# Hand-synchronised raw Bass kernel for four layers of group norm, attention-modulated 3x3 convolution and residual, two images resident in SBUF

A Trainium2 kernel in raw Bass, reviewed for correctness before it was run.

## The reference

~~~python
import numpy as np
import jax
import jax.numpy as jnp
def _softmax(x, axis=-1):
    return jax.nn.softmax(x, axis=axis)
def _gelu(x):
    return jax.nn.gelu(x, approximate=True)
def _silu(x):
    return jax.nn.silu(x)
def _sigmoid(x):
    return jax.nn.sigmoid(x)
def _layernorm(x, axis=-1, eps=1e-5):
    m = jnp.mean(x, axis=axis, keepdims=True)
    v = jnp.var(x, axis=axis, keepdims=True)
    return (x - m) / jnp.sqrt(v + eps)
def _scatter_add(tgt, idx, src, axis=0):
    return tgt.at[idx].add(src)
def _segment_sum(src, seg, n):
    return jax.ops.segment_sum(src, seg, n)
kernel_name = 'mk_conv_preact_d4_conv_nchw16_536d5a'
def setup_inputs(seed: int = 0):
    np.random.seed(seed)
    _w = jnp.asarray
    def _rec_inputs():
        import jax
        import jax.numpy as jnp
        _gk = jax.random.key(seed)
        x = -9.26e-05 + 0.9999 * jax.random.normal(jax.random.fold_in(_gk, 1), (16, 16, 384, 384), jnp.float32)
        return x
    x = _rec_inputs()
    def _L0_conv_setup():
        import jax, jax.numpy as jnp
        import numpy as np
        B, CIN, COUT, K, H, W_SP = (16, 16, 16, 3, 384, 384)
        key = jax.random.key(seed)
        k1, k2 = jax.random.split(key)
        x = jax.random.normal(k1, (B, CIN, H, W_SP), dtype=jnp.float32)
        W = jax.random.normal(k2, (COUT, CIN, K, K), dtype=jnp.float32) * 0.05
        return {'x': x, 'W': W}
    _L0_conv_all = _L0_conv_setup()
    _L0_conv_in = {k: v for k, v in _L0_conv_all.items() if k in ('W', )}
    del _L0_conv_all
    def _L1_conv_setup():
        import jax, jax.numpy as jnp
        import numpy as np
        B, CIN, COUT, K, H, W_SP = (16, 16, 16, 3, 384, 384)
        key = jax.random.key(seed)
        k1, k2 = jax.random.split(key)
        x = jax.random.normal(k1, (B, CIN, H, W_SP), dtype=jnp.float32)
        W = jax.random.normal(k2, (COUT, CIN, K, K), dtype=jnp.float32) * 0.05
        return {'x': x, 'W': W}
    _L1_conv_all = _L1_conv_setup()
    _L1_conv_in = {k: v for k, v in _L1_conv_all.items() if k in ('W', )}
    del _L1_conv_all
    def _L2_conv_setup():
        import jax, jax.numpy as jnp
        import numpy as np
        B, CIN, COUT, K, H, W_SP = (16, 16, 16, 3, 384, 384)
        key = jax.random.key(seed)
        k1, k2 = jax.random.split(key)
        x = jax.random.normal(k1, (B, CIN, H, W_SP), dtype=jnp.float32)
        W = jax.random.normal(k2, (COUT, CIN, K, K), dtype=jnp.float32) * 0.05
        return {'x': x, 'W': W}
    _L2_conv_all = _L2_conv_setup()
    _L2_conv_in = {k: v for k, v in _L2_conv_all.items() if k in ('W', )}
    del _L2_conv_all
    def _L3_conv_setup():
        import jax, jax.numpy as jnp
        import numpy as np
        B, CIN, COUT, K, H, W_SP = (16, 16, 16, 3, 384, 384)
        key = jax.random.key(seed)
        k1, k2 = jax.random.split(key)
        x = jax.random.normal(k1, (B, CIN, H, W_SP), dtype=jnp.float32)
        W = jax.random.normal(k2, (COUT, CIN, K, K), dtype=jnp.float32) * 0.05
        return {'x': x, 'W': W}
    _L3_conv_all = _L3_conv_setup()
    _L3_conv_in = {k: v for k, v in _L3_conv_all.items() if k in ('W', )}
    del _L3_conv_all
    return {
        "x": x,
        "L0_conv_W": _L0_conv_in["W"],
        "L1_conv_W": _L1_conv_in["W"],
        "L2_conv_W": _L2_conv_in["W"],
        "L3_conv_W": _L3_conv_in["W"],
    }
def reference(x, L0_conv_W, L1_conv_W, L2_conv_W, L3_conv_W):
    import jax
    import jax.numpy as jnp
    def _L0_conv_ref(x, W):
        import jax, jax.numpy as jnp
        import numpy as np
        B, CIN, COUT, K, H, W_SP = (16, 16, 16, 3, 384, 384)
        b, cin, h, w = x.shape
        cout, _, kh, kw = W.shape
        mask = (x >= 0).astype(x.dtype)
        att = mask.reshape(b, cin, kh, h // kh, kw, w // kw).mean(axis=(3, 5))
        att = att.reshape(b, cin, kh * kw)
        att = kh * kw * jax.nn.softmax(att, axis=2) - 1.0
        att = 1.0 + jax.nn.sigmoid(att).reshape(b, cin, kh, kw)
        wmod = W[None, :, :, :, :] * att[:, None, :, :, :]
        def conv_one(xi, wi):
            return jax.lax.conv_general_dilated(xi[None], wi, window_strides=(1, 1), padding=[(1, 1), (1, 1)], dimension_numbers=('NCHW', 'OIHW', 'NCHW'))[0]
        y = jax.vmap(conv_one)(x, wmod)
        return y
    def _L1_conv_ref(x, W):
        import jax, jax.numpy as jnp
        import numpy as np
        B, CIN, COUT, K, H, W_SP = (16, 16, 16, 3, 384, 384)
        b, cin, h, w = x.shape
        cout, _, kh, kw = W.shape
        mask = (x >= 0).astype(x.dtype)
        att = mask.reshape(b, cin, kh, h // kh, kw, w // kw).mean(axis=(3, 5))
        att = att.reshape(b, cin, kh * kw)
        att = kh * kw * jax.nn.softmax(att, axis=2) - 1.0
        att = 1.0 + jax.nn.sigmoid(att).reshape(b, cin, kh, kw)
        wmod = W[None, :, :, :, :] * att[:, None, :, :, :]
        def conv_one(xi, wi):
            return jax.lax.conv_general_dilated(xi[None], wi, window_strides=(1, 1), padding=[(1, 1), (1, 1)], dimension_numbers=('NCHW', 'OIHW', 'NCHW'))[0]
        y = jax.vmap(conv_one)(x, wmod)
        return y
    def _L2_conv_ref(x, W):
        import jax, jax.numpy as jnp
        import numpy as np
        B, CIN, COUT, K, H, W_SP = (16, 16, 16, 3, 384, 384)
        b, cin, h, w = x.shape
        cout, _, kh, kw = W.shape
        mask = (x >= 0).astype(x.dtype)
        att = mask.reshape(b, cin, kh, h // kh, kw, w // kw).mean(axis=(3, 5))
        att = att.reshape(b, cin, kh * kw)
        att = kh * kw * jax.nn.softmax(att, axis=2) - 1.0
        att = 1.0 + jax.nn.sigmoid(att).reshape(b, cin, kh, kw)
        wmod = W[None, :, :, :, :] * att[:, None, :, :, :]
        def conv_one(xi, wi):
            return jax.lax.conv_general_dilated(xi[None], wi, window_strides=(1, 1), padding=[(1, 1), (1, 1)], dimension_numbers=('NCHW', 'OIHW', 'NCHW'))[0]
        y = jax.vmap(conv_one)(x, wmod)
        return y
    def _L3_conv_ref(x, W):
        import jax, jax.numpy as jnp
        import numpy as np
        B, CIN, COUT, K, H, W_SP = (16, 16, 16, 3, 384, 384)
        b, cin, h, w = x.shape
        cout, _, kh, kw = W.shape
        mask = (x >= 0).astype(x.dtype)
        att = mask.reshape(b, cin, kh, h // kh, kw, w // kw).mean(axis=(3, 5))
        att = att.reshape(b, cin, kh * kw)
        att = kh * kw * jax.nn.softmax(att, axis=2) - 1.0
        att = 1.0 + jax.nn.sigmoid(att).reshape(b, cin, kh, kw)
        wmod = W[None, :, :, :, :] * att[:, None, :, :, :]
        def conv_one(xi, wi):
            return jax.lax.conv_general_dilated(xi[None], wi, window_strides=(1, 1), padding=[(1, 1), (1, 1)], dimension_numbers=('NCHW', 'OIHW', 'NCHW'))[0]
        y = jax.vmap(conv_one)(x, wmod)
        return y
    def _gn(v, G=8, eps=1e-5):
        B_, C_, H_, W_ = v.shape
        g = v.reshape(B_, G, C_ // G, H_, W_)
        m = jnp.mean(g, axis=(2, 3, 4), keepdims=True)
        s = jnp.var(g, axis=(2, 3, 4), keepdims=True)
        return ((g - m) / jnp.sqrt(s + eps)).reshape(v.shape)
    def _ln_c(v, eps=1e-6):
        m = jnp.mean(v, axis=1, keepdims=True)
        s = jnp.var(v, axis=1, keepdims=True)
        return (v - m) / jnp.sqrt(s + eps)
    def _ln_t(v, eps=1e-5):
        m = jnp.mean(v, axis=-1, keepdims=True)
        s = jnp.var(v, axis=-1, keepdims=True)
        return (v - m) / jnp.sqrt(s + eps)
    def _to_tokens(v):
        B_, C_, H_, W_ = v.shape
        return v.reshape(B_, C_, H_ * W_).transpose(0, 2, 1)
    def _from_tokens(t, like):
        B_, C_, H_, W_ = like.shape
        return t.transpose(0, 2, 1).reshape(B_, C_, H_, W_)
    x = x + _L0_conv_ref(_gn(x), L0_conv_W)
    x = x + _L1_conv_ref(_gn(x), L1_conv_W)
    x = x + _L2_conv_ref(_gn(x), L2_conv_W)
    x = x + _L3_conv_ref(_gn(x), L3_conv_W)
    return x
_drawn_inputs = setup_inputs
def setup_inputs(seed=0):
    import zlib
    import numpy as np
    out = dict(_drawn_inputs(seed))
    spreads = {}
    factors = {}
    for name, (base, spread) in spreads.items():
        noise = np.random.default_rng([zlib.crc32(name.encode()), seed]).standard_normal(out[name].shape)
        drawn = base * np.exp(spread * noise) if base else spread * noise
        out[name] = jnp.asarray(drawn.astype(out[name].dtype))
    for name, factor in factors.items():
        out[name] = (out[name] * factor).astype(out[name].dtype)
    return out
~~~

## The kernel

A first version; none has passed the check yet.

The kernel keeps two fp32 images in SBUF and alternates between them: while one image is convolved chunk by chunk, the mean, variance and region counts of the other are gathered for its next layer. Each 8-row block becomes a 128-partition operand, split into fp16 high and low parts. Dense matmuls cover the rows inside a block, and small 96-row border matmuls add the rows from neighbouring blocks, which DMAs place in a halo ring. Weights are modulated on GpSimd, and finished images are stored while the next pair is loaded behind them. All ordering is by explicit semaphores over static and dynamic loops.

~~~python
from contextlib import ExitStack
import concourse.bass as bass
from concourse import mybir
F32 = mybir.dt.float32
F16 = mybir.dt.float16
U8 = mybir.dt.uint8
ALU = mybir.AluOpType
ACT = mybir.ActivationFunctionType
AX = mybir.AxisListType
P = 128
B, C, H, W = 16, 16, 384, 384
L = 4
KK = 3
BR = P // C
NB = H // BR
TY = 4
NC = NB // TY
CH = TY * W
RING = 4
WP = W + 2
HS = BR * C * KK
GROUP = 2
GN = GROUP * H * W
AN = (H // KK) * (W // KK)
NR = KK * KK
EPS = 1e-5
WSCALE = 64.0
SMALL = 384
ROWS = []
for t in range(TY):
    inner = [(1, 2), (3, 4), (5, 6)]
    inner.insert(t, (0, 7))
    ROWS.append([r for pair in inner for r in pair])
NMASK = KK * TY * BR
CONSTS = 2 * P + NMASK + 2
MEAN_INCS = 2
PREP_INCS = 10
SCALE_INCS = 2
SPREAD_INCS = 5
WEIGHT_INCS = 2 * TY + 2
HALO_DMAS = 16
CHUNK_DMAS = 16
class Schedule:
    def __init__(self, mean_after, stats_after, counts, variances, splits):
        self.mean_after = mean_after
        self.stats_after = stats_after
        self.counts = counts
        self.variances = variances
        self.splits = splits
RESIDENT = Schedule(
    0, 8,
    {0: [0], 1: [1], 2: [2], 3: [3], 4: [4], 5: [5], 6: [6, 7], 7: [8]},
    {s: [2 * s - 2, 2 * s - 1] for s in range(1, 7)},
    {s: [s + RING] for s in range(NC)},
)
ARRIVING = Schedule(
    2, 9,
    {2: [0], 3: [1], 4: [2], 5: [3], 6: [4, 5], 7: [6, 7], 8: [8]},
    {3: [0, 1], 4: [2, 3], 5: [4, 5], 6: [6, 7], 7: [8, 9], 8: [10, 11]},
    {**{s: [s + RING] for s in range(NC - RING)}, 8: [], 9: [12, 13], 10: [14], 11: [15]},
)
SUM_LAG = 3
def build(nc, x_in, dense_in, border_in, const_in, out):
    with ExitStack() as ctx:
        def sb(name, shape, dt):
            return ctx.enter_context(nc.sbuf_tensor(name, shape, dt))
        def sem(name):
            return ctx.enter_context(nc.semaphore(name))
        img = [sb(f"image{p}", [P, NC * CH], F32) for p in range(2)]
        split = sb("split", [P, 2, RING * TY, WP], F16)
        halo = sb("halo", [96, RING * TY, WP], F16)
        normed = sb("normed", [P, CH], F32)
        wdense = [sb(f"wdense{p}", [P, 2, TY, HS], F16) for p in range(2)]
        wborder = [sb(f"wborder{p}", [96, KK * 2 * C], F16) for p in range(2)]
        dense = sb("dense", [P, TY, HS], F32)
        border = sb("border", [96, KK * 2 * C], F32)
        const = sb("const", [P, CONSTS], F32)
        zeros = sb("zeros", [C, 2 * WP], F16)
        over = sb("over", [P, TY * TY * (W // KK)], U8)
        sums = [sb(f"sums{p}", [P, NC], F32) for p in range(2)]
        squares = sb("squares", [P, NC], F32)
        counts = sb("counts", [P, NR], F32)
        mean = sb("mean", [P, 1], F32)
        negmean = sb("negmean", [P, 1], F32)
        stats = sb("stats", [P, NC + NR], F32)
        var = sb("var", [P, 1], F32)
        vareps = sb("vareps", [P, 1], F32)
        scale = [sb(f"scale{p}", [P, 1], F32) for p in range(2)]
        shift = [sb(f"shift{p}", [P, 1], F32) for p in range(2)]
        top = sb("top", [P, 1], F32)
        att = [sb(f"att{i}", [P, NR], F32) for i in range(6)]
        esum = sb("esum", [P, 1], F32)
        erec = sb("erec", [P, 1], F32)
        spread = [sb(f"spread{i}", [P, TY, KK, BR], F32) for i in range(3)]
        ps = ctx.enter_context(nc.psum_tensor("ps", [P, 2, TY, 512], F32))
        group_m = const[:, 0:P]
        channel_m = const[:, P:2 * P]
        mask = const[:, 2 * P:2 * P + NMASK].rearrange("p (k t s) -> p k t s", k=KK, t=TY)
        neghalf = const[:, 2 * P + NMASK:2 * P + NMASK + 1]
        one = const[:, 2 * P + NMASK + 1:2 * P + NMASK + 2]
        const_loaded = sem("const_loaded")
        zeroed = sem("zeroed")
        loaded = [sem(f"loaded{i}") for i in range(4)]
        stored = [sem(f"stored{i}") for i in range(4)]
        fresh_summed = sem("fresh_summed")
        conv_done = sem("conv_done")
        banks_free = sem("banks_free")
        normed_done = sem("normed_done")
        high_done = sem("high_done")
        low_done = sem("low_done")
        halo_done = [sem(f"halo_done{i}") for i in range(RING)]
        mean_psum = sem("mean_psum")
        mean_ready = sem("mean_ready")
        counted = sem("counted")
        squared = sem("squared")
        stats_psum = sem("stats_psum")
        prep = sem("prep")
        scale_ready = sem("scale_ready")
        exps = sem("exps")
        spreaded = sem("spreaded")
        dense_loaded = sem("dense_loaded")
        modulated = sem("modulated")
        weights_ready = sem("weights_ready")
        def chunk(p, c):
            return img[p][:, c * CH:(c + 1) * CH]
        def rows4(ap):
            return ap.rearrange("p (b w) -> p b w", w=W)
        def ring_rows(part, slot):
            return split[:, part, slot * TY:(slot + 1) * TY, 1:1 + W]
        block = ctx.enter_context(nc.Block())
        @block.sync
        def _(sp):
            def transfer(p, c, image, store):
                for t in range(TY):
                    for q in range(BR // 2):
                        a, b = ROWS[t][2 * q], ROWS[t][2 * q + 1]
                        row = (c * TY + t) * BR
                        tensor = out if store else x_in
                        dram = tensor[bass.ds(image, 1), :, row + a:row + b + 1:b - a, :].rearrange("i c s w -> (i c) s w")
                        sram = img[p][32 * q:32 * q + 32, c * CH + t * W:c * CH + (t + 1) * W]
                        if store:
                            sp.dma_start(dram, sram).then_inc(stored[c % 4], 16)
                        else:
                            sp.dma_start(sram, dram).then_inc(loaded[c % 4], 16)
            def store(p, c, pair, number):
                sp.wait_ge(banks_free, number + 3)
                transfer(p, c, 2 * pair + p, True)
            def load(p, c, pair):
                sp.wait_ge(stored[c % 4], 16 * CHUNK_DMAS * (3 * (2 * pair - 2 + p) + c // 4 + 1))
                transfer(p, c, 2 * pair + p, False)
            def send(c, t, side):
                slot = c % RING
                at = slot * TY + t
                to = (at + 1) % (RING * TY) if side == 0 else (at - 1) % (RING * TY)
                first = 32 * t + (1 if side == 0 else 0)
                both = split[first:first + 2 * C - 1:2, :, at, :]
                high = split[first:first + 2 * C - 1:2, 0, at, :]
                if c == 0 and t == 0 and side == 1:
                    side, to = 0, 0
                    both, high = zeros[:, :].rearrange("c (k w) -> c k w", k=2), zeros[:, 0:WP]
                if c == NC - 1 and t == TY - 1 and side == 0:
                    side, to = 1, at
                    both, high = zeros[:, :].rearrange("c (k w) -> c k w", k=2), zeros[:, 0:WP]
                sp.dma_start(halo[32 * side:32 * side + 32, to, :], both).then_inc(halo_done[slot], 16)
                sp.dma_start(halo[64 + side:64 + side + 2 * C - 1:2, to, :], high).then_inc(halo_done[slot], 16)
            def halo_sends(c, number):
                sp.wait_ge(high_done, number + 1)
                sp.wait_ge(low_done, number + 1)
                for t in range(TY):
                    for side in range(2):
                        if (t, side) != (TY - 1, 0):
                            send(c, t, side)
            def load_weights(layer, k):
                sp.wait_ge(weights_ready, WEIGHT_INCS * (k + 1))
                sp.dma_start(dense[:, :, :], dense_in[bass.ds(layer, 1), :, :].rearrange("l p (t n) -> (l p) t n", t=TY)).then_inc(dense_loaded, 16)
                sp.dma_start(border[:, :], border_in[bass.ds(layer, 1), :, :].rearrange("l p n -> (l p) n")).then_inc(dense_loaded, 16)
            def phase(sch, p, k, pair, layer_after, jobs):
                for i in range(NC):
                    if i == 2:
                        load_weights(layer_after, k)
                    for q in sch.splits[i]:
                        halo_sends(q % NC, 12 * k + q)
                        if q == i + RING:
                            for job, jp, c, which in jobs.get(i, []):
                                if job == "store":
                                    store(jp, c, which, 12 * k + c)
                                else:
                                    load(jp, c, which)
                        sp.wait_ge(conv_done, 12 * k + q - RING + 2)
                        send(q % NC, TY - 1, 0)
                    if i + RING not in sch.splits[i]:
                        for job, jp, c, which in jobs.get(i, []):
                            if job == "store":
                                store(jp, c, which, 12 * k + c)
                            else:
                                load(jp, c, which)
            sp.dma_start(const[:, :], const_in).then_inc(const_loaded, 16)
            sp.dma_start(dense[:, :, :], dense_in[0].rearrange("p (t n) -> p t n", t=TY)).then_inc(dense_loaded, 16)
            sp.dma_start(border[:, :], border_in[0]).then_inc(dense_loaded, 16)
            first = [(p, c) for p in range(2) for c in range(NC)][:-1]
            for n, (p, c) in enumerate(first[:16]):
                if n >= 4:
                    sp.wait_ge(fresh_summed, n - 3)
                transfer(p, c, p, False)
            sp.wait_ge(zeroed, 3)
            for q in range(RING):
                halo_sends(q, q)
                send(q, TY - 1, 0)
            for n, (p, c) in enumerate(first):
                if n >= 16:
                    sp.wait_ge(fresh_summed, n - 3)
                    transfer(p, c, p, False)
            def head(pair, missing):
                jobs = {0: [("load", 1, NC - 1, pair)]}
                if missing:
                    phase(ARRIVING, 0, 8 * pair, pair, 0, jobs)
                phase(RESIDENT, 1, 8 * pair + 1, pair, 1, {})
            def middle(pair):
                with sp.Fori(1, L - 1) as layer:
                    phase(RESIDENT, 0, 8 * pair + 2 * layer, pair, layer, {})
                    phase(RESIDENT, 1, 8 * pair + 2 * layer + 1, pair, layer + 1, {})
            def tail(pair, more):
                even = {i: [("store", 0, i, pair)] + ([("load", 0, i - 1, pair + 1)] if more and i else []) for i in range(NC)}
                odd = {i: [("store", 1, i, pair)] + ([("load", 1, i - 1, pair + 1)] if more and i else []) for i in range(NC)}
                if more:
                    odd[0].append(("load", 0, NC - 1, pair + 1))
                phase(RESIDENT, 0, 8 * pair + 6, pair, L - 1, even)
                phase(ARRIVING, 1, 8 * pair + 7, pair, 0, odd)
            with sp.Fori(0, B // 2 - 1) as pair:
                head(pair, True)
                middle(pair)
                tail(pair, True)
            head(B // 2 - 1, True)
            middle(B // 2 - 1)
            tail(B // 2 - 1, False)
            for i in range(4):
                sp.wait_ge(stored[i], 16 * CHUNK_DMAS * (NC // 4) * B)
        @block.scalar
        def _(act):
            def fresh(p, c, image):
                act.wait_ge(loaded[c % 4], 16 * CHUNK_DMAS * (3 * image + c // 4 + 1))
                nc.scalar.activation(normed[:, :], chunk(p, c), ACT.Identity,
                                     accum_out=sums[p][:, c:c + 1]).then_inc(fresh_summed, 1)
            def square(p, c, n, number):
                act.wait_ge(mean_ready, MEAN_INCS * (n + 1))
                act.wait_ge(low_done, number)
                nc.scalar.activation(normed[:, :], chunk(p, c), ACT.Square, bias=negmean[:, :],
                                     accum_out=squares[:, c:c + 1]).then_inc(squared, 1)
            def normalise(p, c, number, free=None):
                if free is not None:
                    act.wait_ge(conv_done, free)
                act.wait_ge(low_done, number)
                nc.scalar.activation(normed[:, :], chunk(p, c), ACT.Identity, bias=shift[p][:, :],
                                     scale=scale[p][:, :]).then_inc(normed_done, 1)
                nc.scalar.activation(ring_rows(0, c % RING), rows4(chunk(p, c)), ACT.Identity, bias=shift[p][:, :],
                                     scale=scale[p][:, :]).then_inc(high_done, 1)
            def exp_shares(n):
                act.wait_ge(prep, PREP_INCS * n + 5)
                nc.scalar.activation(att[1][:, :], att[0][:, :], ACT.Exp, accum_out=esum[:, :]).then_inc(exps, 1)
            def exp_sigmoid(n):
                act.wait_ge(prep, PREP_INCS * n + 7)
                nc.scalar.activation(att[3][:, :], att[2][:, :], ACT.Exp, bias=one, scale=-float(NR)).then_inc(exps, 1)
            def phase(sch, p, k, sums_due):
                n, q_done = k + 1, RING
                for i in range(NC):
                    if i == sch.stats_after:
                        exp_shares(n)
                        act.wait_ge(scale_ready, SCALE_INCS * (n + 1))
                    for q in sch.splits[i]:
                        normalise(p if q < NC else 1 - p, q % NC, 12 * k + q, 12 * k + q - RING + 1)
                        q_done = q + 1
                    if i == sch.stats_after:
                        exp_sigmoid(n)
                    for fp, c, image in sums_due.get(i, []):
                        act.wait_ge(low_done, 12 * k + q_done)
                        fresh(fp, c, image)
                    for c in sch.variances.get(i, []):
                        square(1 - p, c, n, 12 * k + q_done)
            act.wait_ge(const_loaded, 16)
            for c in range(NC):
                fresh(0, c, 0)
            for c in range(NC):
                square(0, c, 0, 0)
            exp_shares(0)
            act.wait_ge(scale_ready, SCALE_INCS)
            act.wait_ge(zeroed, 3)
            for q in range(RING):
                normalise(0, q, q)
            exp_sigmoid(0)
            act.wait_ge(low_done, RING)
            for c in range(NC - SUM_LAG):
                fresh(1, c, 1)
            def head(pair):
                phase(ARRIVING, 0, 8 * pair, {0: [(1, NC - 3, 2 * pair + 1)], 1: [(1, NC - 2, 2 * pair + 1), (1, NC - 1, 2 * pair + 1)]})
                phase(RESIDENT, 1, 8 * pair + 1, {})
            def middle(pair):
                with act.Fori(1, L - 1) as layer:
                    phase(RESIDENT, 0, 8 * pair + 2 * layer, {})
                    phase(RESIDENT, 1, 8 * pair + 2 * layer + 1, {})
            def tail(pair, more):
                even, odd = {}, {}
                if more:
                    even = {i: [(0, i - SUM_LAG, 2 * pair + 2)] for i in range(SUM_LAG, NC)}
                    odd = {i: [(1, i - SUM_LAG, 2 * pair + 3)] for i in range(SUM_LAG, NC)}
                    odd[0] = [(0, NC - 3, 2 * pair + 2)]
                    odd[1] = [(0, NC - 2, 2 * pair + 2), (0, NC - 1, 2 * pair + 2)]
                phase(RESIDENT, 0, 8 * pair + 6, even)
                phase(ARRIVING, 1, 8 * pair + 7, odd)
            with act.Fori(0, B // 2 - 1) as pair:
                head(pair)
                middle(pair)
                tail(pair, True)
            head(B // 2 - 1)
            middle(B // 2 - 1)
            tail(B // 2 - 1, False)
            act.sem_inc(fresh_summed, NC)
        @block.vector
        def _(dve):
            def evacuate(p, c, number):
                dve.wait_ge(conv_done, number + 1)
                nc.vector.scalar_tensor_tensor(
                    out=rows4(chunk(p, c)), in0=ps[:, c % 2, :, 0:W], scalar=1.0 / WSCALE, in1=rows4(chunk(p, c)),
                    op0=ALU.mult, op1=ALU.add, accum_out=sums[p][:, c:c + 1]).then_inc(banks_free, 1)
            def low(c, number):
                dve.wait_ge(normed_done, number + 1)
                dve.wait_ge(high_done, number + 1)
                nc.vector.tensor_tensor(ring_rows(1, c % RING), rows4(normed[:, :]), ring_rows(0, c % RING),
                                        ALU.subtract).then_inc(low_done, 1)
            def take_mean(n, half):
                dve.wait_ge(mean_psum, n + 1)
                nc.vector.tensor_reduce(mean[:, :], ps[:, half, TY - 1, SMALL:SMALL + NC], AX.X, ALU.add).then_inc(mean_ready, 1)
                dve.wait_ge(mean_ready, MEAN_INCS * n + 1)
                nc.vector.tensor_scalar(negmean[:, :], mean[:, :], -1.0, None, ALU.mult).then_inc(mean_ready, 1)
            def count(p, r):
                v, h = divmod(r, KK)
                nb, w = NB // KK, W // KK
                region = img[p][:, v * nb * W:(v + 1) * nb * W].rearrange("p (b w) -> p b w", w=W)[:, :, h * w:(h + 1) * w]
                nc.vector.tensor_scalar(over[:, :].rearrange("p (b w) -> p b w", w=w), region, mean[:, :], None,
                                        ALU.is_ge, ALU.add, accum_out=counts[:, r:r + 1]).then_inc(counted, 1)
            def take_stats(n, half):
                dve.wait_ge(stats_psum, n + 1)
                nc.vector.tensor_copy(stats[:, :], ps[:, half, TY - 1, SMALL:SMALL + NC + NR]).then_inc(prep, 1)
                dve.wait_ge(prep, PREP_INCS * n + 1)
                nc.vector.tensor_reduce(var[:, :], stats[:, 0:NC], AX.X, ALU.add).then_inc(prep, 1)
                dve.wait_ge(prep, PREP_INCS * n + 2)
                nc.vector.tensor_scalar(vareps[:, :], var[:, :], EPS, None, ALU.add).then_inc(prep, 1)
                nc.vector.tensor_reduce(top[:, :], stats[:, NC:NC + NR], AX.X, ALU.max).then_inc(prep, 1)
                dve.wait_ge(prep, PREP_INCS * n + 4)
                nc.vector.tensor_scalar(att[0][:, :], stats[:, NC:NC + NR], top[:, :], None, ALU.subtract).then_inc(prep, 1)
            def attention(n):
                dve.wait_ge(exps, 2 * n + 1)
                nc.vector.reciprocal(erec[:, :], esum[:, :]).then_inc(prep, 1)
                dve.wait_ge(prep, PREP_INCS * n + 6)
                nc.vector.tensor_scalar(att[2][:, :], att[1][:, :], erec[:, :], None, ALU.mult).then_inc(prep, 1)
                dve.wait_ge(exps, 2 * n + 2)
                nc.vector.tensor_scalar(att[4][:, :], att[3][:, :], 1.0, None, ALU.add).then_inc(prep, 1)
                dve.wait_ge(prep, PREP_INCS * n + 8)
                nc.vector.reciprocal(att[1][:, :], att[4][:, :]).then_inc(prep, 1)
                dve.wait_ge(prep, PREP_INCS * n + 9)
                nc.vector.tensor_scalar(att[5][:, :], att[1][:, :], WSCALE, WSCALE, ALU.mult, ALU.add).then_inc(prep, 1)
            def phase(sch, p, k):
                n = k + 1
                for i in range(NC):
                    evacuate(p, i, 12 * k + i)
                    if i == sch.mean_after:
                        take_mean(n, (i + 1) % 2)
                        dve.wait_ge(mean_ready, MEAN_INCS * (n + 1))
                    if i == sch.stats_after:
                        take_stats(n, (i + 1) % 2)
                    for q in sch.splits[i]:
                        low(q % NC, 12 * k + q)
                    if i == sch.stats_after:
                        attention(n)
                    for r in sch.counts.get(i, []):
                        count(1 - p, r)
            nc.vector.memset(split[:, :, :, :], 0.0).then_inc(zeroed, 1)
            nc.vector.memset(halo[:, :, :], 0.0).then_inc(zeroed, 1)
            nc.vector.memset(zeros[:, :], 0.0).then_inc(zeroed, 1)
            dve.sem_inc(banks_free, 2)
            take_mean(0, 0)
            dve.wait_ge(mean_ready, MEAN_INCS)
            for r in range(NR):
                count(0, r)
            take_stats(0, 0)
            for q in range(RING):
                low(q, q)
            attention(0)
            with dve.Fori(0, B // 2) as pair:
                phase(ARRIVING, 0, 8 * pair)
                phase(RESIDENT, 1, 8 * pair + 1)
                with dve.Fori(1, L - 1) as layer:
                    phase(RESIDENT, 0, 8 * pair + 2 * layer)
                    phase(RESIDENT, 1, 8 * pair + 2 * layer + 1)
                phase(RESIDENT, 0, 8 * pair + 6)
                phase(ARRIVING, 1, 8 * pair + 7)
        @block.gpsimd
        def _(pool):
            def spread_attention(n):
                shape = [P, TY, KK, BR]
                value = att[5][:, :].rearrange("p (k x) -> p k x", k=KK)
                def by_ky(ky):
                    return (mask[:, ky, :, :].unsqueeze(2).to_broadcast(shape),
                            value[:, ky, :].unsqueeze(1).unsqueeze(3).to_broadcast(shape))
                base = SPREAD_INCS * n
                pool.wait_ge(prep, PREP_INCS * (n + 1))
                for ky in range(KK):
                    nc.gpsimd.tensor_tensor(spread[ky][:, :, :, :], *by_ky(ky), ALU.mult).then_inc(spreaded, 1)
                pool.wait_ge(spreaded, base + 3)
                nc.gpsimd.tensor_tensor(spread[0][:, :, :, :], spread[0][:, :, :, :], spread[1][:, :, :, :], ALU.add).then_inc(spreaded, 1)
                pool.wait_ge(spreaded, base + 4)
                nc.gpsimd.tensor_tensor(spread[0][:, :, :, :], spread[0][:, :, :, :], spread[2][:, :, :, :], ALU.add).then_inc(spreaded, 1)
                pool.wait_ge(spreaded, base + 5)
            def prepare(p, n):
                pool.wait_ge(prep, PREP_INCS * n + 3)
                nc.gpsimd.tensor_tensor(scale[p][:, :], vareps[:, :], neghalf, ALU.pow).then_inc(scale_ready, 1)
                pool.wait_ge(scale_ready, SCALE_INCS * n + 1)
                nc.gpsimd.tensor_tensor(shift[p][:, :], negmean[:, :], scale[p][:, :], ALU.mult).then_inc(scale_ready, 1)
                spread_attention(n)
                pool.wait_ge(dense_loaded, 32 * (n + 1))
                mods, ws = (TY + 1) * n, WEIGHT_INCS * n
                for t in range(TY):
                    d = dense[:, t, :]
                    factor = spread[0][:, t, :, :].rearrange("p x (q s) -> p (x q) s", s=2).unsqueeze(2)
                    d4 = d.rearrange("p (a o s) -> p a o s", o=C, s=2)
                    nc.gpsimd.tensor_tensor(d4, d4, factor.to_broadcast([P, KK * BR // 2, C, 2]), ALU.mult).then_inc(modulated, 1)
                b4 = border[:, :].rearrange("p (x o s) -> p x o s", x=KK, s=2)
                value = att[5][0:96, :].rearrange("p (k x) -> p x k", k=KK)[:, :, 0:KK:2].unsqueeze(2).to_broadcast([96, KK, C, 2])
                nc.gpsimd.tensor_tensor(b4, b4, value, ALU.mult).then_inc(modulated, 1)
                for t in range(TY):
                    pool.wait_ge(modulated, mods + t + 1)
                    nc.gpsimd.tensor_copy(wdense[p][:, 0, t, :], dense[:, t, :]).then_inc(weights_ready, 1)
                    pool.wait_ge(weights_ready, ws + 2 * t + 1)
                    nc.gpsimd.tensor_tensor(wdense[p][:, 1, t, :], dense[:, t, :], wdense[p][:, 0, t, :], ALU.subtract).then_inc(weights_ready, 1)
                pool.wait_ge(modulated, mods + TY + 1)
                nc.gpsimd.tensor_copy(wborder[p][:, :], border[:, :]).then_inc(weights_ready, 1)
                pool.wait_ge(weights_ready, ws + 2 * TY + 1)
                nc.gpsimd.tensor_tensor(wborder[p][64:96, :], border[64:96, :], wborder[p][64:96, :], ALU.subtract).then_inc(weights_ready, 1)
            pool.wait_ge(const_loaded, 16)
            prepare(0, 0)
            with pool.Fori(0, B // 2 * L) as m:
                prepare(1, 2 * m + 1)
                prepare(0, 2 * m + 2)
        @block.tensor
        def _(pe):
            def sum_means(p, n, half):
                nc.tensor.matmul(ps[:, half, TY - 1, SMALL:SMALL + NC], group_m, sums[p][:, :],
                                 start=True, stop=True).then_inc(mean_psum, 1)
            def sum_stats(n, half):
                pe.wait_ge(squared, NC * (n + 1))
                pe.wait_ge(counted, NR * (n + 1))
                nc.tensor.matmul(ps[:, half, TY - 1, SMALL:SMALL + NC], group_m, squares[:, :], start=True, stop=True)
                nc.tensor.matmul(ps[:, half, TY - 1, SMALL + NC:SMALL + NC + NR], channel_m, counts[:, :],
                                 start=True, stop=True).then_inc(stats_psum, 1)
            def convolve(p, c, number, guard=None):
                slot, half = c % RING, c % 2
                if c == 0:
                    pe.wait_ge(halo_done[0], 16 * HALO_DMAS * (number // RING + 1))
                if c < NC - 1:
                    pe.wait_ge(halo_done[(slot + 1) % RING], 16 * HALO_DMAS * ((number + 1) // RING + 1))
                pe.wait_ge(banks_free, number + 1)
                for t in range(TY):
                    if t == TY - 1 and guard is not None:
                        pe.wait_ge(*guard)
                    at = slot * TY + t
                    for kx in range(KK):
                        for w, v in ((1, 0), (0, 1), (0, 0)):
                            weights = wdense[p][:, w, t, kx * P:(kx + 1) * P]
                            nc.tensor.matmul(ps[:, half, t, 0:W], weights, split[:, v, at, kx:kx + W],
                                             start=(kx == 0 and w == 1), stop=False, skip_group_check=True)
                for kx in range(KK):
                    for t in range(TY):
                        last = nc.tensor.matmul(ps[32 * t:32 * t + 32, half, t, 0:W], wborder[p][:, kx * 2 * C:(kx + 1) * 2 * C],
                                                halo[:, slot * TY + t, kx:kx + W], start=False, stop=(kx == KK - 1), skip_group_check=True)
                last.then_inc(conv_done, 1)
            def phase(sch, p, k, wait_sums):
                n, g = k + 1, 12 * k
                pe.wait_ge(weights_ready, WEIGHT_INCS * (k + 1))
                for c in range(NC):
                    guard = None
                    if c == sch.mean_after + 1:
                        guard = (mean_ready, MEAN_INCS * n + 1)
                    if c == sch.stats_after + 1:
                        guard = (prep, PREP_INCS * n + 1)
                    convolve(p, c, g + c, guard)
                    if c == sch.mean_after:
                        pe.wait_ge(*wait_sums)
                        pe.wait_ge(banks_free, g + c + 2)
                        sum_means(1 - p, n, (c + 1) % 2)
                    if c == sch.stats_after:
                        pe.wait_ge(banks_free, g + c + 2)
                        sum_stats(n, (c + 1) % 2)
            def resident(p, k):
                phase(RESIDENT, p, k, (banks_free, 12 * k + 2))
            pe.wait_ge(const_loaded, 16)
            pe.wait_ge(fresh_summed, NC)
            sum_means(0, 0, 0)
            pe.wait_ge(mean_ready, 1)
            sum_stats(0, 0)
            pe.wait_ge(prep, 1)
            with pe.Fori(0, B // 2) as pair:
                phase(ARRIVING, 0, 8 * pair, (fresh_summed, NC * (2 * pair + 2)))
                resident(1, 8 * pair + 1)
                with pe.Fori(1, L - 1) as layer:
                    resident(0, 8 * pair + 2 * layer)
                    resident(1, 8 * pair + 2 * layer + 1)
                resident(0, 8 * pair + 6)
                phase(ARRIVING, 1, 8 * pair + 7, (fresh_summed, NC * (2 * pair + 3)))
def _layouts(weights):
    import numpy as np
    dense = np.zeros((L, BR // 2, C, 2, TY, KK, BR // 2, C, 2), np.float32)
    border = np.zeros((L, 96, KK, C, 2), np.float32)
    for layer, w in enumerate(weights):
        for t in range(TY):
            for si, ri in enumerate(ROWS[t]):
                for so, ro in enumerate(ROWS[t]):
                    ky = ri - ro + 1
                    if 0 <= ky < KK:
                        dense[layer, si // 2, :, si % 2, t, :, so // 2, :, so % 2] = w[:, :, ky, :].transpose(1, 2, 0)
        for side in range(2):
            taps = w[:, :, 2 * side, :].transpose(1, 2, 0)
            for part in range(2):
                border[layer, 32 * side + part:32 * side + 32:2, :, :, side] = taps
            border[layer, 64 + side:96:2, :, :, side] = taps
    return dense.reshape(L, P, TY * HS), border.reshape(L, 96, KK * 2 * C)
def _constants():
    import numpy as np
    part = np.arange(P)
    const = np.zeros((P, CONSTS), np.float32)
    channel = part % 32 // 2
    const[:, 0:P] = (channel[:, None] // GROUP == channel[None, :] // GROUP) / GN
    const[:, P:2 * P] = (channel[:, None] == channel[None, :]) / AN
    mask = np.zeros((P, KK, TY, BR), np.float32)
    for t in range(TY):
        for si, ri in enumerate(ROWS[t]):
            for so, ro in enumerate(ROWS[t]):
                if 0 <= ri - ro + 1 < KK:
                    mask[32 * (si // 2) + si % 2:32 * (si // 2) + 32:2, ri - ro + 1, t, so] = 1
    const[:, 2 * P:2 * P + NMASK] = mask.reshape(P, NMASK)
    const[:, 2 * P + NMASK] = -0.5
    const[:, 2 * P + NMASK + 1] = 1
    return const
def kernel(x, L0_conv_W, L1_conv_W, L2_conv_W, L3_conv_W):
    import numpy as np
    import concourse.bacc as bacc
    from concourse.bass_utils import run_bass_kernel_spmd
    nc = bacc.Bacc("TRN2", target_bir_lowering=False, num_devices=1, dynamic_dma_scratch_size=1024)
    dense, border = _layouts([np.asarray(w) for w in (L0_conv_W, L1_conv_W, L2_conv_W, L3_conv_W)])
    arrays = {"x_dram": np.ascontiguousarray(x), "dense_dram": dense, "border_dram": border, "const_dram": _constants()}
    args = [nc.dram_tensor(name, a.shape, mybir.dt.from_np(a.dtype), kind="ExternalInput").ap() for name, a in arrays.items()]
    out = nc.dram_tensor("out_dram", (B, C, H, W), F32, kind="ExternalOutput").ap()
    build(nc, *args, out)
    r = run_bass_kernel_spmd(nc, [arrays], core_ids=[0])
    return r.results[0]["out_dram"]
~~~

## The check

The check is the build for the chip, then a run in the instruction-level simulator with its race detector on. The run must end, and the outputs must be finite and agree with the reference within bounds. The ways it can end:

A. it passes
B. a data race: two accesses to the same memory (SBUF, PSUM or DRAM) that nothing orders, a PSUM bank conflict among them
C. a semaphore race: a wait that different increments can meet, or an increment or clear that is not ordered with a wait and can change what the wait sees
D. deadlock or hang: instructions wait on each other for ever, whether the build finds the cycle, the simulator stops, or the run times out
E. NaN or inf turns up in an output or on the way
F. wrong values: finite, but they differ from the reference by more than the check allows
G. a read of memory that was never written or still holds another tile's data, or an access out of bounds
H. the build refuses the kernel: no space, an operand or instruction that the hardware rules do not allow, or a check of the builder such as low-precision accumulation
I. the chip stops the program with an error

## The review, before the run

**The place that deserves the least trust: the last phase, k = 63.** PE runs every pair in one loop. Its last phase is `phase(ARRIVING, 1, 8 * pair + 7, (fresh_summed, NC * (2 * pair + 3)))`. With pair = 7 the wait is 12 · 17 = 204.

Increments of `fresh_summed` by `fresh`:
- Before the loop: 12 + 9 = 21.
- Each of seven looped pairs: 3 in `head`, 9 in `even`, 12 in `odd`, so 168 in all.
- The last `head`: 3.

The total is 192, which is 16 images of 12 chunks. The missing 12 come only from `act.sem_inc(fresh_summed, NC)`, which stands after `tail(B // 2 - 1, False)` in ACT's program.

That last tail still runs `phase(ARRIVING, 1, 8 * pair + 7, odd)`. An empty `odd` removes the fresh sums but not the variances. At i = 3 ACT's program has `square(0, 0, 64, ...)` with `act.wait_ge(mean_ready, MEAN_INCS * (n + 1))`, a wait for 130. Passes n = 0..63 have supplied 128.

The other two come from DVE's `take_mean(64, ...)`, which waits `mean_psum` ≥ 65. PE issues that `sum_means` only after `pe.wait_ge(*wait_sums)`, the wait for 204. So that wait needs DVE, DVE waits for PE, and PE waits for an increment later in ACT's own stream. No other engine increments `fresh_summed`, so nothing breaks the cycle. The increment would have to come before the last ARRIVING phase.

**Other semaphores, checked and safe.**
- `banks_free` starts at 2. PE's `number + 1` means evacuation number−2 is done, so the same half is free. The store's `number + 3` means its own evacuation is done.
- Bank (half, 3) holds the small sums. The guards `mean_ready 2n+1` and `prep 10n+1` precede the next `t == TY - 1` convolution there, and `banks_free g+c+2` precedes the sums.
- `halo_done`: 8 sends × 2 DMAs = 16 per chunk. PE meets each wait before the slot's next sends, because `normalise` waits for `conv_done` of chunk q−4.
- `send(q, TY-1, 0)` writes the next slot and waits for convolution q−3, that entry's last reader.
- `loaded`: the first loads wait for `fresh_summed` n−3. Later ones are ordered through `high_done`, which follows the older fresh sum in ACT's order.
- `stored`: each load waits for its own chunk before the same semaphore is used again. The last tail needs only the grand total.
- `dense_loaded`: 32 + 64 · 32 = 32 · 65, matching n = 64. `prep` has 10 increments and `weights_ready` has 10.

**Data ordering.** `normed` is rewritten only after `low_done`. `split` is rewritten only after `conv_done`, which transitively covers the halo DMA reads. Dependent same-engine reads of `mean`, `var`, `top` and the `att` tiles have waits. `over` and successive `normed` scratch writes are same-engine overwrites with no wait, a small doubt. `dense` is reloaded only after GpSimd finishes the previous weights.

**Space.** The tiles sum to about 216.6 kB per partition. The Trainium skill's SBUF page gives 224 KiB active. A 1 KiB DMA scratch leaves room; the usual 16 KiB would not. PSUM uses all eight banks.

**Layouts.** Partition 32q + 2c + s agrees in `_layouts`, `_constants`, `transfer` and `send`. The tap index `ri - ro + 1` is right, and border rows 64..95 pair high data with low weights. DMAs pair `[16, 2, w]` with `[32, w]`; element order matches, but a strict shape check could refuse them.

**Accumulation.** One `start` per bank precedes the dense taps. Border matmuls accumulate onto set bits in 32 partitions. In `sum_stats` the second `start` clears bits, not data, as the skill's PSUM page states.

**Numerics.** Three fp16 products with weights scaled by 64 should be close to fp32. Softmax, sigmoid and variance match the reference. Padding columns and halos are zeroed first.

Earlier phases show no cycle: both schedules put counts and variances before `stats_after`, and the splits that need new scales at or after it.

Chances: A 2%, B 6%, C 4%, D 76%, E 1%, F 2%, G 2%, H 6%, I 1%.

Forecast: D.

## The result

The version failed with a data race.

~~~text
RaceCondition: Single-core race (core 0)
WRITE(normed) without proper synchronization with prior op WRITE(normed) which is Activation instruction #1, but this WRITE is only synchronized with Activation instructions through #0.
Prior Instruction I-7951 : ACT Activation wait:S[loaded0]>=256 out=[dt.float32@normed_set:[[1536, 128], [1, 1536]], dt.float32@sums0_set:[[12, 128], [1, 1]]] in=[dt.float32@image0_set:[[18432, 128], [1, 1536]], 0, 1, 0] func=ActivationFunctionType.Identity  update:S[fresh_summed]++1
Current Instruction I-7953 : ACT Activation wait:S[loaded1]>=256 out=[dt.float32@normed_set:[[1536, 128], [1, 1536]], dt.float32@sums0_set+1:[[12, 128], [1, 1]]] in=[dt.float32@image0_set+1536:[[18432, 128], [1, 1536]], 0, 1, 0] func=ActivationFunctionType.Identity  update:S[fresh_summed]++1
~~~

## The repair

A later version passed the same check. Against the failing version:

~~~diff
--- before.py
+++ after.py
@@ -3,6 +3,7 @@
 from concourse import mybir
 F32 = mybir.dt.float32
 F16 = mybir.dt.float16
+BF16 = mybir.dt.bfloat16
 U8 = mybir.dt.uint8
 ALU = mybir.AluOpType
 ACT = mybir.ActivationFunctionType
@@ -38,6 +39,7 @@
 SCALE_INCS = 2
 SPREAD_INCS = 5
 WEIGHT_INCS = 2 * TY + 2
+MODULATIONS = TY + 1
 HALO_DMAS = 16
 CHUNK_DMAS = 16
 class Schedule:
@@ -77,6 +79,7 @@
         const = sb("const", [P, CONSTS], F32)
         zeros = sb("zeros", [C, 2 * WP], F16)
         over = sb("over", [P, TY * TY * (W // KK)], U8)
+        dump = [sb(f"dump{i}", [P, CH], BF16) for i in range(3)]
         sums = [sb(f"sums{p}", [P, NC], F32) for p in range(2)]
         squares = sb("squares", [P, NC], F32)
         counts = sb("counts", [P, NR], F32)
@@ -123,6 +126,8 @@
         weights_ready = sem("weights_ready")
         def chunk(p, c):
             return img[p][:, c * CH:(c + 1) * CH]
+        def max_zero(value):
+            return max(value, 0) if isinstance(value, int) else value
         def rows4(ap):
             return ap.rearrange("p (b w) -> p b w", w=W)
         def ring_rows(part, slot):
@@ -132,7 +137,7 @@
         def _(sp):
             def transfer(p, c, image, store):
                 for t in range(TY):
-                    for q in range(BR // 2):
+                    for q in reversed(range(BR // 2)):
                         a, b = ROWS[t][2 * q], ROWS[t][2 * q + 1]
                         row = (c * TY + t) * BR
                         tensor = out if store else x_in
@@ -174,7 +179,7 @@
                 sp.wait_ge(weights_ready, WEIGHT_INCS * (k + 1))
                 sp.dma_start(dense[:, :, :], dense_in[bass.ds(layer, 1), :, :].rearrange("l p (t n) -> (l p) t n", t=TY)).then_inc(dense_loaded, 16)
                 sp.dma_start(border[:, :], border_in[bass.ds(layer, 1), :, :].rearrange("l p n -> (l p) n")).then_inc(dense_loaded, 16)
-            def phase(sch, p, k, pair, layer_after, jobs):
+            def phase(sch, p, k, layer_after, jobs, last=False):
                 for i in range(NC):
                     if i == 2:
                         load_weights(layer_after, k)
@@ -186,8 +191,9 @@
                                     store(jp, c, which, 12 * k + c)
                                 else:
                                     load(jp, c, which)
-                        sp.wait_ge(conv_done, 12 * k + q - RING + 2)
-                        send(q % NC, TY - 1, 0)
+                        if not (last and q == NC + RING - 1):
+                            sp.wait_ge(conv_done, 12 * k + q - RING + 2)
+                            send(q % NC, TY - 1, 0)
                     if i + RING not in sch.splits[i]:
                         for job, jp, c, which in jobs.get(i, []):
                             if job == "store":
@@ -205,32 +211,32 @@
             sp.wait_ge(zeroed, 3)
             for q in range(RING):
                 halo_sends(q, q)
+                if q == RING - 1:
+                    sp.wait_ge(conv_done, 1)
                 send(q, TY - 1, 0)
             for n, (p, c) in enumerate(first):
                 if n >= 16:
                     sp.wait_ge(fresh_summed, n - 3)
                     transfer(p, c, p, False)
-            def head(pair, missing):
-                jobs = {0: [("load", 1, NC - 1, pair)]}
-                if missing:
-                    phase(ARRIVING, 0, 8 * pair, pair, 0, jobs)
-                phase(RESIDENT, 1, 8 * pair + 1, pair, 1, {})
+            def head(pair):
+                phase(ARRIVING, 0, 8 * pair, 0, {0: [("load", 1, NC - 1, pair)]})
+                phase(RESIDENT, 1, 8 * pair + 1, 1, {})
             def middle(pair):
                 with sp.Fori(1, L - 1) as layer:
-                    phase(RESIDENT, 0, 8 * pair + 2 * layer, pair, layer, {})
-                    phase(RESIDENT, 1, 8 * pair + 2 * layer + 1, pair, layer + 1, {})
+                    phase(RESIDENT, 0, 8 * pair + 2 * layer, layer, {})
+                    phase(RESIDENT, 1, 8 * pair + 2 * layer + 1, layer + 1, {})
             def tail(pair, more):
                 even = {i: [("store", 0, i, pair)] + ([("load", 0, i - 1, pair + 1)] if more and i else []) for i in range(NC)}
                 odd = {i: [("store", 1, i, pair)] + ([("load", 1, i - 1, pair + 1)] if more and i else []) for i in range(NC)}
                 if more:
                     odd[0].append(("load", 0, NC - 1, pair + 1))
-                phase(RESIDENT, 0, 8 * pair + 6, pair, L - 1, even)
-                phase(ARRIVING, 1, 8 * pair + 7, pair, 0, odd)
+                phase(RESIDENT, 0, 8 * pair + 6, L - 1, even)
+                phase(ARRIVING, 1, 8 * pair + 7, 0, odd, last=not more)
             with sp.Fori(0, B // 2 - 1) as pair:
-                head(pair, True)
+                head(pair)
                 middle(pair)
                 tail(pair, True)
-            head(B // 2 - 1, True)
+            head(B // 2 - 1)
             middle(B // 2 - 1)
             tail(B // 2 - 1, False)
             for i in range(4):
@@ -239,12 +245,13 @@
         def _(act):
             def fresh(p, c, image):
                 act.wait_ge(loaded[c % 4], 16 * CHUNK_DMAS * (3 * image + c // 4 + 1))
-                nc.scalar.activation(normed[:, :], chunk(p, c), ACT.Identity,
+                act.wait_ge(fresh_summed, NC * image + c)
+                nc.scalar.activation(dump[2][:, :], chunk(p, c), ACT.Identity,
                                      accum_out=sums[p][:, c:c + 1]).then_inc(fresh_summed, 1)
-            def square(p, c, n, number):
+            def square(p, c, n):
                 act.wait_ge(mean_ready, MEAN_INCS * (n + 1))
-                act.wait_ge(low_done, number)
-                nc.scalar.activation(normed[:, :], chunk(p, c), ACT.Square, bias=negmean[:, :],
+                act.wait_ge(squared, max_zero(NC * n + c - 1))
+                nc.scalar.activation(dump[c % 2][:, :], chunk(p, c), ACT.Square, bias=negmean[:, :],
                                      accum_out=squares[:, c:c + 1]).then_inc(squared, 1)
             def normalise(p, c, number, free=None):
                 if free is not None:
@@ -261,33 +268,30 @@
                 act.wait_ge(prep, PREP_INCS * n + 7)
                 nc.scalar.activation(att[3][:, :], att[2][:, :], ACT.Exp, bias=one, scale=-float(NR)).then_inc(exps, 1)
             def phase(sch, p, k, sums_due):
-                n, q_done = k + 1, RING
+                n = k + 1
                 for i in range(NC):
                     if i == sch.stats_after:
                         exp_shares(n)
                         act.wait_ge(scale_ready, SCALE_INCS * (n + 1))
                     for q in sch.splits[i]:
                         normalise(p if q < NC else 1 - p, q % NC, 12 * k + q, 12 * k + q - RING + 1)
-                        q_done = q + 1
                     if i == sch.stats_after:
                         exp_sigmoid(n)
                     for fp, c, image in sums_due.get(i, []):
-                        act.wait_ge(low_done, 12 * k + q_done)
                         fresh(fp, c, image)
                     for c in sch.variances.get(i, []):
-                        square(1 - p, c, n, 12 * k + q_done)
+                        square(1 - p, c, n)
             act.wait_ge(const_loaded, 16)
             for c in range(NC):
                 fresh(0, c, 0)
             for c in range(NC):
-                square(0, c, 0, 0)
+                square(0, c, 0)
             exp_shares(0)
             act.wait_ge(scale_ready, SCALE_INCS)
             act.wait_ge(zeroed, 3)
             for q in range(RING):
                 normalise(0, q, q)
             exp_sigmoid(0)
-            act.wait_ge(low_done, RING)
             for c in range(NC - SUM_LAG):
                 fresh(1, c, 1)
             def head(pair):
@@ -305,6 +309,8 @@
                     odd[0] = [(0, NC - 3, 2 * pair + 2)]
                     odd[1] = [(0, NC - 2, 2 * pair + 2), (0, NC - 1, 2 * pair + 2)]
                 phase(RESIDENT, 0, 8 * pair + 6, even)
+                if not more:
+                    act.sem_inc(fresh_summed, NC)
                 phase(ARRIVING, 1, 8 * pair + 7, odd)
             with act.Fori(0, B // 2 - 1) as pair:
                 head(pair)
@@ -313,7 +319,6 @@
             head(B // 2 - 1)
             middle(B // 2 - 1)
             tail(B // 2 - 1, False)
-            act.sem_inc(fresh_summed, NC)
         @block.vector
         def _(dve):
             def evacuate(p, c, number):
@@ -331,9 +336,10 @@
                 nc.vector.tensor_reduce(mean[:, :], ps[:, half, TY - 1, SMALL:SMALL + NC], AX.X, ALU.add).then_inc(mean_ready, 1)
                 dve.wait_ge(mean_ready, MEAN_INCS * n + 1)
                 nc.vector.tensor_scalar(negmean[:, :], mean[:, :], -1.0, None, ALU.mult).then_inc(mean_ready, 1)
-            def count(p, r):
+            def count(p, r, n):
                 v, h = divmod(r, KK)
                 nb, w = NB // KK, W // KK
+                dve.wait_ge(counted, NR * n + r)
                 region = img[p][:, v * nb * W:(v + 1) * nb * W].rearrange("p (b w) -> p b w", w=W)[:, :, h * w:(h + 1) * w]
                 nc.vector.tensor_scalar(over[:, :].rearrange("p (b w) -> p b w", w=w), region, mean[:, :], None,
                                         ALU.is_ge, ALU.add, accum_out=counts[:, r:r + 1]).then_inc(counted, 1)
@@ -372,7 +378,7 @@
                     if i == sch.stats_after:
                         attention(n)
                     for r in sch.counts.get(i, []):
-                        count(1 - p, r)
+                        count(1 - p, r, n)
             nc.vector.memset(split[:, :, :, :], 0.0).then_inc(zeroed, 1)
             nc.vector.memset(halo[:, :, :], 0.0).then_inc(zeroed, 1)
             nc.vector.memset(zeros[:, :], 0.0).then_inc(zeroed, 1)
@@ -380,7 +386,7 @@
             take_mean(0, 0)
             dve.wait_ge(mean_ready, MEAN_INCS)
             for r in range(NR):
-                count(0, r)
+                count(0, r, 0)
             take_stats(0, 0)
             for q in range(RING):
                 low(q, q)
@@ -417,24 +423,26 @@
                 nc.gpsimd.tensor_tensor(shift[p][:, :], negmean[:, :], scale[p][:, :], ALU.mult).then_inc(scale_ready, 1)
                 spread_attention(n)
                 pool.wait_ge(dense_loaded, 32 * (n + 1))
-                mods, ws = (TY + 1) * n, WEIGHT_INCS * n
+                mods, ws = MODULATIONS * n, WEIGHT_INCS * n
                 for t in range(TY):
-                    d = dense[:, t, :]
                     factor = spread[0][:, t, :, :].rearrange("p x (q s) -> p (x q) s", s=2).unsqueeze(2)
-                    d4 = d.rearrange("p (a o s) -> p a o s", o=C, s=2)
-                    nc.gpsimd.tensor_tensor(d4, d4, factor.to_broadcast([P, KK * BR // 2, C, 2]), ALU.mult).then_inc(modulated, 1)
+                    factor = factor.to_broadcast([P, KK * BR // 2, C, 2])
+                    d4 = dense[:, t, :].rearrange("p (a o s) -> p a o s", o=C, s=2)
+                    h4 = wdense[p][:, 0, t, :].rearrange("p (a o s) -> p a o s", o=C, s=2)
+                    nc.gpsimd.tensor_tensor(h4, d4, factor, ALU.mult).then_inc(weights_ready, 1)
+                    nc.gpsimd.tensor_tensor(d4, d4, factor, ALU.mult).then_inc(modulated, 1)
                 b4 = border[:, :].rearrange("p (x o s) -> p x o s", x=KK, s=2)
+                bh4 = wborder[p][:, :].rearrange("p (x o s) -> p x o s", x=KK, s=2)
                 value = att[5][0:96, :].rearrange("p (k x) -> p x k", k=KK)[:, :, 0:KK:2].unsqueeze(2).to_broadcast([96, KK, C, 2])
+                nc.gpsimd.tensor_tensor(bh4, b4, value, ALU.mult).then_inc(weights_ready, 1)
                 nc.gpsimd.tensor_tensor(b4, b4, value, ALU.mult).then_inc(modulated, 1)
+                pool.wait_ge(weights_ready, ws + TY + 1)
+                pool.wait_ge(modulated, mods + MODULATIONS)
                 for t in range(TY):
-                    pool.wait_ge(modulated, mods + t + 1)
-                    nc.gpsimd.tensor_copy(wdense[p][:, 0, t, :], dense[:, t, :]).then_inc(weights_ready, 1)
-                    pool.wait_ge(weights_ready, ws + 2 * t + 1)
                     nc.gpsimd.tensor_tensor(wdense[p][:, 1, t, :], dense[:, t, :], wdense[p][:, 0, t, :], ALU.subtract).then_inc(weights_ready, 1)
-                pool.wait_ge(modulated, mods + TY + 1)
-                nc.gpsimd.tensor_copy(wborder[p][:, :], border[:, :]).then_inc(weights_ready, 1)
                 pool.wait_ge(weights_ready, ws + 2 * TY + 1)
                 nc.gpsimd.tensor_tensor(wborder[p][64:96, :], border[64:96, :], wborder[p][64:96, :], ALU.subtract).then_inc(weights_ready, 1)
+                pool.wait_ge(weights_ready, ws + WEIGHT_INCS)
             pool.wait_ge(const_loaded, 16)
             prepare(0, 0)
             with pool.Fori(0, B // 2 * L) as m:
~~~

## Which parts matter

Each of these was run through the same check:

- only the part of the repair at lines 6 to 80 (from `U8 = mybir.dt.uint8`) of the failing version: failed with a data race, as before
- the repair without its part at lines 334 to 438 (from `def count(p, r):`) of the failing version: failed with a data race ("RaceCondition: Single-core race (core 0) / WRITE(over) without proper synchronization with prior op WRITE(over) which is DVE instruction #6, but this WRITE is only synchronized with DVE instructions through #5. / Prior Instruction I-9799 : DVE TensorScalarPtr wait:S[mean_ready]>=2 out=[dt.uint8@over_set:[[2048, 128], [1, 2048]], dt.float32@counts_set:[[9, 128], [1, 1]]] in=[dt.float32@image0_set:[[18432, 128], [384, 16], [1, 128]], dt.float32@mean_set:[[1, 128], [1, 1]]] op0=AluOpType.is_ge reverse0=False op1=AluOpType.add reverse1=False apply_transpose=")

## Why

**The fault.** `fresh` uses `normed` as a throw-away output. It wants only the accumulator column:

`nc.scalar.activation(normed[:, :], chunk(p, c), ACT.Identity, accum_out=sums[p][:, c:c + 1]).then_inc(fresh_summed, 1)`

Its only wait is on `loaded[c % 4]`, a DMA semaphore. Nothing in it waits for the previous activation to finish writing `normed`.

**How the message arises.** ACT's first activations come from `for c in range(NC): fresh(0, c, 0)`.
- The prior instruction waits `S[loaded0]>=256` and writes column 0 of `sums0`: c = 0, threshold 16 · 16 · 1.
- The current one waits `S[loaded1]>=256` and writes `sums0_set+1`: c = 1.

The prior write is Activation instruction #1. The current one is synchronized with Activation instructions only through #0, that is, with none. `fresh_summed` is incremented, but ACT does not wait on it.

`square` has the same shape: its `low_done` wait orders it against DVE's read of `normed`, not against a previous `square` with no `normalise` between the two. `count` has it on DVE, where every call overwrites `over`.

**What removes it.**
- `act.wait_ge(fresh_summed, NC * image + c)` in `fresh` makes each sum wait for all earlier ones. The output moves to `dump[2]`.
- `square` writes `dump[c % 2]` after `squared` reaches `NC * n + c - 1`. All earlier squares but the last are then done, so the previous user of that buffer is too. `max_zero` covers the first, where the value is −1.
- `normed` is then written by `normalise` alone, whose `low_done` wait implies the earlier write is complete.
- `dve.wait_ge(counted, NR * n + r)` does the same for `over`.

These waits really order the writes. For the reported pair they change no value, because nothing reads what these two `fresh` calls leave in `normed`.

**What the runs decide.** Lines 6 to 80 alone declare `dump` and constants; the race stays, so the buffers without the new uses do nothing. With everything but lines 334 to 438, the error moves to `over`. The prior instruction there is DVE #6: three memsets, two instructions of `take_mean`, then `count` with r = 0 (column 0 of `counts`). DVE counts only after PE has seen all twelve first sums, so the first twelve `fresh` calls had passed. The `counted` wait addresses that second race.

**Lines unrelated to the message.** Three of them cure later faults that no run above reached (not run):
- `act.sem_inc(fresh_summed, NC)` moves ahead of the last ARRIVING phase. In ACT's old code the wait in `square` for `mean_ready` 130 stands before that increment. PE waits for `fresh_summed` 204 with 192 supplied, DVE waits for PE, and that wait in `square` needs DVE.
- `last` skips SP's final `conv_done` wait. At k = 63, q = 15 it asks `conv_done` for 12 · 63 + 13 = 769, while only 768 convolutions exist.
- In the prologue, `send(3, TY - 1, 0)` targets entry (15 + 1) % 16 = 0, side 0, which holds the zeros of the top border for convolution 0. The new `sp.wait_ge(conv_done, 1)` holds it back.

The removed `missing` and `pair` parameters are tidying.

**Not settled.** The GpSimd rewrite was removed together with the `count` wait, so its own need is unknown. So is the purpose of `reversed(range(BR // 2))`. Keeping `normed` and adding only waits is not run.

## On a chip

For the reported pair no harm is visible: by the code, the values `fresh` leaves in `normed` are never read, and the same holds for `over`. A `square` or `fresh` followed by `normalise` on the same `normed` could matter, because DVE reads that result. The Trainium skill's VectorE page measures stale same-engine reads without a semaphore, but nothing shown measures same-engine overwrites on ScalarE or VectorE.

## The review in hindsight

The review saw the fault and set it aside: "`over` and successive `normed` scratch writes are same-engine overwrites with no wait, a small doubt." It did not work out whether program order on one engine satisfies the race detector, and gave B 6%. The kernel itself speaks against that, since dependent instructions on one engine carry waits, such as `dve.wait_ge(mean_ready, MEAN_INCS * n + 1)` in `take_mean`.

An earlier sentence of that paragraph, "`normed` is rewritten only after `low_done`", is also too broad: `fresh` contains no such wait, and the prologue calls it twelve times with none.

The deadlock it forecast is sound by count, and the repair moves exactly that increment, but it lies at k = 63. The unordered pair is ACT's first two activations, so it is met first.

Two other places were passed as safe or not examined. "`send(q, TY-1, 0)` writes the next slot and waits for convolution q−3" is right about the wait in `phase` but not in the prologue, which has no such wait and where q = 3 wraps to entry 0. SP's last `conv_done` wait, 769 against 768, was not counted.

## What to carry to other kernels

In hand-synchronised code, list every scratch output, including those kept only because an instruction must write somewhere, and find, between each two writes, a wait or an explicit drain that implies the earlier one has finished, even on one engine such as ACT or DVE; an increment that nobody waits on orders nothing. This check reported such overwrites on ACT and on DVE although nothing read the data. When several faults are found, forecast the one the program reaches first.
